# Two-layer transformer tower: softmax attention, Chebyshev linear attention, routed experts

A Trainium2 kernel in raw Bass, and a series of changes to it. Each change is traced through the code, then its result is given.

The kernel runs a tower of two layers over 2048 tokens: an embedding gather with softmax attention and routed experts, then Chebyshev-feature linear attention with a second set of experts. Each stage is an `nc.Block` that gives each engine it uses a program of its own, and counting semaphores order the hand-overs between them. Most activations are held in SBUF, among others in `mem.h`, `mem.xw` and a shared `mem.arena`, the query and key parts pass through DRAM `mem.qk_dram`, while all matmuls go through the eight PSUM banks of `mem.ps`. The router scatters token rows into DRAM `rows`, whose unused places hold pad rows written at the start. The expert stage walks those rows in 128-row tiles, with four slots for `xg`, `meta` and `y`, and the Pool adds each result tile into `acc` by an indirect DMA.

## The inputs

The reference program's inputs, by name, type and shape:

~~~text
x: int32 [2, 1024]
L0_tok_weight: float32 [50257, 256]
L0_tok_scales: float32 [50257, 2]
L0_attn_Wq: float32 [256, 256]
L0_attn_Wk: float32 [256, 256]
L0_attn_Wv: float32 [256, 256]
L0_attn_Wo: float32 [256, 256]
L0_attn_bo: float32 [256]
L0_ffn_gate_w: float32 [256, 8]
L0_ffn_gate_b: float32 [8]
L0_ffn_sw1: float32 [1, 256, 512]
L0_ffn_sb1: float32 [1, 512]
L0_ffn_sw2: float32 [1, 256, 256]
L0_ffn_sb2: float32 [1, 256]
L0_ffn_rw1: float32 [8, 256, 512]
L0_ffn_rb1: float32 [8, 512]
L0_ffn_rw2: float32 [8, 256, 256]
L0_ffn_rb2: float32 [8, 256]
L1_attn_w_in: float32 [768, 256]
L1_attn_w_out: float32 [256, 256]
L1_attn_beta: float32 [16, 11]
L1_ffn_gate_w: float32 [8, 256]
L1_ffn_gate_up_w: float32 [8, 2048, 256]
L1_ffn_down_w: float32 [8, 256, 1024]
~~~

## The kernel

This version passes the check below. Parts that the changes do not touch are left out, as marked.

~~~python
from contextlib import ExitStack
import numpy as np
import concourse.bass as bass
from concourse import mybir
F32 = mybir.dt.float32
BF16 = mybir.dt.bfloat16
I32 = mybir.dt.int32
U32 = mybir.dt.uint32
ALU = mybir.AluOpType
ACT = mybir.ActivationFunctionType
AX = mybir.AxisListType
P = 128
B, S, D = 2, 1024, 256
T = B * S
NT = T // P
KD = D // P
H, DH = 16, 16
HG = 4
NG = H // HG
NIT = B * NG
QT = S // P
N = 512
NE = 8
TOP_K = 2
NRT = (TOP_K * T) // P + NE - 1
F0, F1 = 256, 1024
M = 11
VOCAB = 50257
LN_EPS = 1e-5
DEN_EPS = 1e-8
C_W = D
C_ID = D + NE + 1
ROW = C_ID + 1
TRASH = P
Q_PARTS = (0, 0, 1, 1, 0, 2)
K_PARTS = (0, 1, 0, 1, 2, 0)
KROWS = 16 * len(Q_PARTS)
KMAX = KROWS + 3
K_IDENT = 0
K_TRI = K_IDENT + P
K_BLOCK = K_TRI + P
K_LT = K_BLOCK + P
K_J128 = K_LT + NE * NE
K_J = K_J128 + NT
K_PAD = K_J + NRT
K_TOK = K_PAD + ROW
K_ALL = K_TOK + NT
ARENA = 35840
class Arena:
    def __init__(self, tensor, at):
        self.tensor, self.at = tensor, at
    def take(self, words, parts=P):
        piece = self.tensor[0:parts, self.at:self.at + words]
        self.at += words
        assert self.at <= ARENA, self.at
        return piece
# ... lines 57 to 82 left out
def norm_apply(nc, mem, xn_ready):
    for i in range(NT):
        nc.vector.tensor_scalar(mem.xw[:, i, 0:D], mem.h[:, i, :], mem.mv[:, i, 0:1], mem.rstd[:, i:i + 1],
                                ALU.subtract, ALU.mult).then_inc(xn_ready, 1)
# ... lines 87 to 100 left out
def stage_embed_qkv(nc, mem, io, sem):
# ... lines 102 to 117 left out
    NP = 16
    with nc.Block() as block:
        @block.sync
        def _(sp):
            sp.dma_start(mem.ids[:, :], io["ids"]).then_inc(ids_in, 16)
            sp.dma_start(mem.const[:, :], io["const"]).then_inc(const_in, 16)
            sp.dma_start(wqk[:, 0, :, :], io["wq"]).then_inc(w_in, 16)
            sp.dma_start(wqk[:, 1, :, :], io["wk"]).then_inc(w_in, 16)
# ... lines 126 to 128 left out
            sp.wait_ge(const_in, 16)
            pad = mem.const[:, K_PAD:K_PAD + ROW]
            for rows, n in ((mem.rows0[T:, :], NRT), (mem.rows1, NRT)):
                sp.dma_start(rows.rearrange("(j p) c -> p j c", p=P),
                             pad[:, None, :].broadcast_to([P, n, ROW])).then_inc(mem.pads_in, 16)
            for n in range(NP):
                c, w, o = n // 4, (n // 2) % 2, n % 2
# ... lines 136 to 141 left out
            sp.wait_ge(w_in, 16 * 5)
            sp.wait_ge(mem.pads_in, 32)
        @block.gpsimd
        def _(pool):
            nc.gpsimd.memset(mem.KO[KROWS:KMAX, :, :, :], 1.0).then_inc(filled, 1)
            pool.wait_ge(filled, 1)
            nc.gpsimd.memset(mem.vst[:, :, :, :, DH:DH + 1], 1.0).then_inc(filled, 1)
            pool.wait_ge(filled, 2)
            nc.gpsimd.memset(mem.vst[:, :, :, :, DH + 1:32], 0.0).then_inc(filled, 1)
            pool.wait_ge(filled, 3)
            nc.gpsimd.memset(mem.MP[:, :, :], 0.0).then_inc(filled, 1)
            pool.wait_ge(ids_in, 16)
            for i in range(NT):
                nc.gpsimd.indirect_dma_start(
                    out=emb[:, i, :], out_offset=None, in_=io["tok"],
                    in_offset=bass.IndirectOffsetOnAxis(ap=mem.ids[:, i:i + 1].bitcast(U32), axis=0),
                    bounds_check=VOCAB - 1, oob_is_err=False).then_inc(gathered[i // 4], 16)
        @block.vector
        def _(dve):
            link = step_counter(dve, step)
            dve.wait_ge(const_in, 16)
            nc.vector.tensor_copy(mem.ident_bf[:, :], mem.ident)
            nc.vector.memset(mem.ones_bf[:, :], 1.0)
            nc.vector.memset(mem.zero_bf[:, :], 0.0)
            nc.vector.memset(mem.ones[:, :], 1.0)
            nc.vector.tensor_copy(mem.tri_bf[:, :], mem.const[:, K_TRI:K_TRI + P])
            for c in range(4):
                g = slice(4 * c, 4 * c + 4)
                dve.wait_ge(gathered[c], 64)
                nc.vector.tensor_scalar(sc2[:, g, :], emb[:, g, D:D + 2], 1e-8, 2.0, ALU.max, ALU.mult).then_inc(h_ready, 1)
                nc.vector.tensor_scalar(emb[:, g, 0:D], emb[:, g, 0:D], 0.0, 0.5, ALU.is_ge, ALU.subtract).then_inc(h_ready, 1)
                dve.wait_ge(h_ready, 3 * c + 2)
                nc.vector.tensor_tensor(
                    mem.h[:, g, :].rearrange("p i (g c) -> p i g c", g=2),
                    emb[:, g, 0:D].rearrange("p i (g c) -> p i g c", g=2),
                    sc2[:, g, :, None].broadcast_to([P, 4, 2, P]), ALU.mult).then_inc(h_ready, 1)
            def tile_of_h(i):
                if i % 4 == 0:
                    dve.wait_ge(h_ready, 3 * (i // 4) + 3)
# ... lines 181 to 245 left out
def stage_attention(nc, mem, sem):
# ... lines 247 to 254 left out
    UH = 2 * QT
    MH = HG * 4 * 2
    QO, KO = mem.QO, mem.KO
    def halves(it):
        return ((it, 0), (it, 1))
# ... lines 260 to 265 left out
    with nc.Block() as block:
        @block.sync
        def _(sp):
            def load(it):
                for w, X, PARTS in ((0, QO, Q_PARTS), (1, KO, K_PARTS)):
                    for j, part in enumerate(PARTS):
                        src = mem.qk_dram[w, part, it * 64:(it + 1) * 64, :].rearrange("(h d) t -> d h t", h=HG)
                        sp.dma_start(X[16 * j:16 * j + 16, it % 3, :, :], src).then_inc(qk_in[it % 3], 16)
# ... lines 274 to 294 left out
        @block.gpsimd
        def _(pool):
            def max_parts(G, qb):
                pool.wait_ge(nm_ready, G + 1)
                if not (type(G) is int and G < 2):
                    pool.wait_ge(mt_ready, G - 1)
                nm = mem.NM[:, qb, :]
                mp = mem.MP[:, qb:qb + 1, 0:48].rearrange("p o (a c) -> p o a c", a=3)
                nc.gpsimd.tensor_copy(mp[:, 0, 0, :], nm).then_inc(mp_step, 1)
                pool.wait_ge(mp_step, 4 * G + 1)
                nc.gpsimd.tensor_tensor(mem.mr[:, qb, :], nm, mp[:, 0, 0, :], ALU.subtract).then_inc(mp_step, 1)
                pool.wait_ge(mp_step, 4 * G + 2)
                nc.gpsimd.tensor_copy(mp[:, 0, 1, :], mem.mr[:, qb, :]).then_inc(mp_step, 1)
                pool.wait_ge(mp_step, 4 * G + 3)
                nc.gpsimd.tensor_tensor(mp[:, 0, 2, :], mem.mr[:, qb, :], mp[:, 0, 1, :],
                                        ALU.subtract).then_inc(mp_step, 1)
# ... lines 311 to 314 left out
            def body(it, s, last=False):
                if not last:
                    pool.wait_ge(pv_done, UH * (2 * it + 1))
                    stage_v(it + 1, (s + 1) % 3)
                    max_parts(2 * it + 2, 0)
                    max_parts(2 * it + 3, 1)
# ... lines 321 to 328 left out
        def _(act):
            def keep_rows(G, qb, bank):
                act.wait_ge(mt_ready, G + 1)
                if not (type(G) is int and G < 2):
                    act.wait_ge(row_out, 16 * (G - 1))
                nc.scalar.activation(mem.mTs[0:48, qb, :],
                                     mem.ps[0:48, bank, 0:64].bitcast(BF16), ACT.Copy).then_inc(mt_kept, 1)
            def keep_out(half, qb):
                act.wait_ge(pv_done, UH * (half + 1))
# ... lines 338 to 340 left out
            def body(it, s, last=False):
                for qb in (0, 1):
                    for u in range(UH):
                        U = 2 * UH * it + UH * qb + u
                        act.wait_ge(st_ready, U + 1)
                        if not (type(it) is int and U < 4):
                            act.wait_ge(pv_done, U - 3)
                        nc.scalar.activation(mem.e[:, u % 4, :], mem.ps[:, 2 * (u % 2):2 * (u % 2) + 2, :],
                                             ACT.Exp).then_inc(exp_done, 1)
                        if u == 1 and not (type(it) is int and it == 0 and qb == 0):
                            keep_out(2 * it + qb - 1, 1 - qb)
                        if u == 7:
                            if not (last and qb == 1) and not (type(it) is int and it == 0 and qb == 0):
                                keep_rows(2 * it + qb + 1, 1 - qb, 7 - qb)
# ... lines 355 to 359 left out
        def _(dve):
# ... lines 361 to 367 left out
            def negate_max(G, qb):
# ... lines 369 to 371 left out
                nc.vector.tensor_reduce(mem.NM[:, qb, :], mem.MX[:, qb, :, :, :].rearrange("p h q k -> p (h q) k"),
                                        AX.X, ALU.max, negate=True).then_inc(nm_ready, 1)
            def normalise(half, it, qb):
                dve.wait_ge(outT_ready, half + 1)
# ... lines 376 to 378 left out
                nc.vector.tensor_scalar(mem.den[:, :].rearrange("p (q h) -> p q h", q=4), o[:, :, :, DH],
                                        DEN_EPS, None, ALU.add).then_inc(norm_step, 1)
                dve.wait_ge(norm_step, 2 * half + 1)
                nc.vector.reciprocal(mem.den[:, :], mem.den[:, :]).then_inc(norm_step, 1)
# ... lines 383 to 389 left out
            def body(it, s, last=False):
                for qb in (0, 1):
                    first = type(it) is int and it == 0 and qb == 0
                    for u in range(UH):
                        if not last:
                            row_max(2 * it + 2 + qb, qb, 2 * u)
                            row_max(2 * it + 2 + qb, qb, 2 * u + 1)
                        if u == 1 and not first and not (last and qb == 1):
                            negate_max(2 * it + qb + 1, 1 - qb)
                        if u == 12 and not first:
                            normalise(2 * it + qb - 1, it if qb == 1 else it - 1, 1 - qb)
# ... lines 401 to 407 left out
        def _(pe):
            def score_block(G, qb, s, mb, first=False):
# ... lines 410 to 413 left out
                nc.tensor.matmul(mem.ps[:, 4 + mb % 2, :], QO[0:KROWS, s, hh, q0:q0 + P],
                                 KO[0:KROWS, s, hh, kh * N:(kh + 1) * N], start=True, stop=True).then_inc(ms_ready, 1)
            def turn_max(G, qb, bank):
                pe.wait_ge(mp_step, 4 * G + 4)
                nc.tensor.transpose(mem.ps[:, bank, 0:64].bitcast(BF16), mem.MP[:, qb, :],
                                    mem.ident_bf[:, :]).then_inc(mt_ready, 1)
# ... lines 420 to 427 left out
            def scores_t(it, s, qb, u, wait):
                U = 2 * UH * it + UH * qb + u
# ... lines 430 to 439 left out
            def times_v(it, s, qb, u):
                U = 2 * UH * it + UH * qb + u
# ... lines 442 to 448 left out
            def body(it, s, last=False):
                fixed0 = type(it) is int and it == 0
                for qb in (0, 1):
                    first = fixed0 and qb == 0
                    for u in range(UH):
                        if u < UH - 1:
                            scores_t(it, s, qb, u + 1, not (first and u == 0))
                        elif qb == 0:
                            scores_t(it, s, 1, 0, True)
                        elif not last:
                            scores_t(it + 1, (s + 1) % 3, 0, 0, True)
                        if not last:
                            if qb == 0 and u == 0:
                                pe.wait_ge(qk_in[(s + 1) % 3], slot_value(it, s))
                            score_block(2 * it + 2 + qb, qb, (s + 1) % 3, 2 * u)
                            score_block(2 * it + 2 + qb, qb, (s + 1) % 3, 2 * u + 1)
                        if u == 0:
                            if qb == 0:
                                pe.wait_ge(v_staged, it + 1)
                            if fixed0:
                                pe.wait_ge(mt_kept, qb + 1)
                            else:
                                pe.wait_ge(norm_done, 2 * it + qb - 1)
                        if u == 5 and not first and not (last and qb == 1):
                            pe.wait_ge(po_ready, 2 * it + qb)
                            turn_max(2 * it + qb + 1, 1 - qb, 7 - qb)
                        if u == 9 and not first:
                            turn_out(2 * it + qb - 1, None if (last and qb == 1) else 2 * it + qb + 1, 1 - qb)
                        times_v(it, s, qb, u)
# ... lines 478 to 502 left out
def add_projection(nc, dve, mem, projected, h_ready):
    for i in range(NT):
        dve.wait_ge(projected, 2 * (i // 2) + 2)
        nc.vector.tensor_tensor(mem.h[:, i, :], mem.ps[:, i // 2, (i % 2) * D:(i % 2 + 1) * D],
                                mem.h[:, i, :], ALU.add).then_inc(h_ready, 1)
def stage_router(nc, mem, io, sem, layer):
    t = f"c{layer}_"
# ... lines 510 to 523 left out
    with nc.Block() as block:
        @block.sync
        def _(sp):
# ... lines 527 to 534 left out
            sp.dma_start(acc[0:T, :].rearrange("(i p) c -> p i c", p=P), mem.h[:, :, :]).then_inc(stored, 16)
            sp.dma_start(acc[T:T + TRASH, :], mem.h[:, 0, :]).then_inc(stored, 16)
            if n_shared:
                sp.wait_ge(slots_ready, 1)
                sp.dma_start(rows[0:T, :].rearrange("(i p) c -> p i c", p=P), mem.xw[:, :, :]).then_inc(stored, 16)
            sp.wait_ge(stored, 48 if n_shared else 32)
        @block.gpsimd
        def _(pool):
            pool.wait_ge(slots_ready, 1)
            for k in range(TOP_K):
                for i in range(NT):
                    nc.gpsimd.indirect_dma_start(
                        out=rows, out_offset=bass.IndirectOffsetOnAxis(ap=mem.slots[:, k, i:i + 1].bitcast(U32), axis=0),
                        in_=mem.xw[:, i, :], in_offset=None,
                        bounds_check=(n_shared + NRT) * P - 1, oob_is_err=False).then_inc(sent, 16)
            pool.wait_ge(sent, 16 * TOP_K * NT)
        @block.scalar
        def _(act):
# ... lines 553 to 665 left out
        def _(pe):
# ... lines 667 to 681 left out
            pe.wait_ge(mask_ready, 1)
            nc.tensor.matmul(mem.ps[:, 1, 0:NT * NE], mem.zero_bf, mem.mask_bf, start=True, stop=False)
            for d in range(1, NT):
                nc.tensor.matmul(mem.ps[:, 1, d * NE:NT * NE], mem.ones_bf[:, :], mem.mask_bf[:, 0:(NT - d) * NE],
                                 start=False, stop=False, skip_group_check=True)
            nc.tensor.matmul(mem.ps[:, 1, 0:NT * NE], mem.tri_bf, mem.mask_bf, start=False, stop=True)
            for i in range(NT):
                ins = nc.tensor.matmul(mem.ps[:, 2, 0:NE], mem.ones_bf[:, :], mem.mask_bf[:, i * NE:(i + 1) * NE],
                                       start=(i == 0), stop=(i == NT - 1))
            ins.then_inc(counted, 1)
def stage_experts(nc, mem, io, sem, layer):
# ... lines 693 to 699 left out
    FT = F // P
    acc = mem.acc[layer]
    xg = a.take(4 * ROW).rearrange("p (s c) -> p s c", s=4)
    meta = a.take(4 * (ROW - D)).rearrange("p (s c) -> p s c", s=4)
    xgT = a.take(2 * D).rearrange("p (s k t) -> p s k t", s=2, k=KD)
    pre = a.take(2 * 2 * F0).rearrange("p (s f) -> p s f", s=2)
    g = a.take(2 * F).rearrange("p (s f) -> p s f", s=2)
    hact = a.take(2 * F).rearrange("p (s f) -> p s f", s=2)
    hT = a.take(2 * F).rearrange("p (s c t) -> p s c t", s=2, c=FT)
    y0 = a.take(2 * D).rearrange("p (s c) -> p s c", s=2)
    y = a.take(4 * D).rearrange("p (s c) -> p s c", s=4)
    if layer == 1:
        assert a.at <= mem.ring_at
    XT, GU = 0, (1, 2) if layer == 0 else (1, 3)
    HT, Y = (3, 4) if layer == 0 else (5, 7)
    loaded = [sem(f"{t}loaded{s}") for s in range(4)]
    xT_ps, xT_kept, gu_ps, pre_ready, g_ready, hact_ready, hT_ps, hT_kept, y_ps, y_step, y_ready, added, w_loaded = (
        sem(t + n) for n in ("xT_ps", "xT_kept", "gu", "pre", "g", "hact", "hT_ps", "hT_kept", "y_ps", "y_step",
                             "y", "added", "w_loaded"))
    meta_kept, h_back = sem(t + "meta"), sem(t + "h_back")
    Y1 = 1
    def steps(body, engine):
        for j in range(HEAD):
            body(j, j % 4)
        with engine.Fori(0, (n_tiles - 2 - HEAD) // 4) as r:
            for u in range(HEAD, HEAD + 4):
                body(4 * r + u, u % 4, r, u)
        for j in range(n_tiles - 2, n_tiles + 1):
            body(j, j % 4)
    HEAD = 5
    assert (n_tiles - 2 - HEAD) % 4 == 0
    def fixed(j):
        return type(j) is int
    with nc.Block() as block:
        @block.sync
        def _(sp):
            if layer == 1:
                sp.sem_inc(y_ps, Y1)
                for o in range(NE):
                    if o >= 2:
# ... lines 740 to 744 left out
                                 io["gu"][bass.ds(e, 1), :, :].rearrange("o p n -> (o p) n")).then_inc(w_loaded, 16)
                    sp.dma_start(mem.ring_dn[:, o % 2, :],
                                 io["dn"][bass.ds(e, 1), :, :].rearrange("o p n -> (o p) n")).then_inc(w_loaded, 16)
                    sp.wait_ge(w_loaded, 32 * (o + 1))
            else:
                sp.sem_inc(y_ps, Y1)
                sp.wait_ge(mem.experts_in, 64)
                sp.wait_ge(added, 16 * n_tiles)
                sp.dma_start(mem.h[:, :, :], acc[0:T, :].rearrange("(i p) c -> p i c", p=P)).then_inc(h_back, 16)
                sp.wait_ge(h_back, 16)
        @block.gpsimd
        def _(pool):
            def load(j, slot, row0):
                nc.gpsimd.dma_start(xg[:, slot, :], rows[row0, :]).then_inc(loaded[slot], 16)
            def body(j, s, r=None, u=None):
                if not fixed(j) or j + 4 < n_tiles:
                    row0 = j * P + 4 * P if fixed(j) else nc.gpsimd.snap(j * P + 4 * P)
                    pool.wait_ge(xT_kept, 2 * j + 2)
                    pool.wait_ge(meta_kept, j + 1)
                    load(j + 4, s, bass.ds(row0, P))
                if not fixed(j) or j >= 1:
                    pool.wait_ge(y_ready, j)
                    if not fixed(j) or j >= 2:
                        pool.wait_ge(added, 16 * j - 16)
                    pool.wait_ge(mem.pads_in, 32)
                    nc.gpsimd.indirect_dma_start(
                        out=acc, out_offset=bass.IndirectOffsetOnAxis(
                            ap=meta[:, (s - 1) % 4, C_ID - D:C_ID - D + 1].bitcast(U32), axis=0),
                        in_=y[:, (s - 1) % 4, :], in_offset=None, compute_op=ALU.add).then_inc(added, 16)
            for j in range(4):
                load(j, j, bass.ds(j * P, P))
            for j in range(HEAD):
                body(j, j % 4)
            n_loop = (n_tiles - 4 - HEAD) // 4
            with nc.gpsimd.Fori(0, n_loop) as r:
                for u in range(HEAD, HEAD + 4):
                    body(4 * r + u, u % 4, r, u)
            for j in range(4 * n_loop + HEAD, n_tiles + 1):
                body(j, j % 4)
            pool.wait_ge(added, 16 * n_tiles)
        @block.scalar
        def _(act):
            def body(j, s, r=None, u=None):
                p = s % 2
                if not fixed(j) or j < n_tiles - 1:
                    keep_rows(j + 1, (s + 1) % 4)
                if not fixed(j) or j >= 1:
                    act.wait_ge(hT_ps, j)
                    if not fixed(j) or j >= 3:
                        act.wait_ge(y_ps, j - 2 + Y1)
                    for q in range(0, FT, 4):
                        w = min(4, FT) * P
                        nc.scalar.activation(
                            hT[:, 1 - p, q:q + min(4, FT), :].rearrange("p c t -> p (c t)"),
                            mem.ps[:, HT + q // 4, 0:w], ACT.Copy).then_inc(hT_kept, 1)
                if not fixed(j) or j < n_tiles:
                    if not fixed(j) or j >= 2:
                        act.wait_ge(hact_ready, j - 1)
                    if layer == 0:
                        act.wait_ge(pre_ready, j + 1)
                        nc.scalar.activation(g[:, p, :], pre[:, p, 0:F], ACT.Silu).then_inc(g_ready, 1)
                    else:
                        act.wait_ge(gu_ps, j + 1)
                        for q in range(2):
                            ins = nc.scalar.activation(g[:, p, q * N:(q + 1) * N], mem.ps[:, GU[0] + q, :], ACT.Gelu)
                            ins.then_inc(g_ready, 1)
            def keep_rows(j, s):
# ... lines 812 to 814 left out
                if not fixed(j) or j >= 4:
                    act.wait_ge(added, 16 * j - 48)
                nc.scalar.activation(meta[:, s, 0:NE + 1], xg[:, s, D:C_ID], ACT.Copy).then_inc(xT_kept, 1)
                nc.scalar.activation(xgT[:, s % 2, :, :].rearrange("p k t -> p (k t)"),
                                     mem.ps[:, XT, 0:D], ACT.Copy).then_inc(xT_kept, 1)
# ... lines 820 to 822 left out
        def _(dve):
            if layer == 0:
                dve.wait_ge(mem.experts_in, 64)
            def keep_token(j, s):
                dve.wait_ge(loaded_value(j, s)[0], loaded_value(j, s)[1])
                if not fixed(j) or j >= 4:
                    dve.wait_ge(added, 16 * j - 48)
                nc.vector.tensor_copy(meta[:, s, NE + 1:NE + 2].bitcast(I32),
                                      xg[:, s, C_ID:C_ID + 1].bitcast(I32)).then_inc(meta_kept, 1)
            fill = {}
            def loaded_value(j, s):
# ... lines 834 to 836 left out
            def body(j, s, r=None, u=None):
                p = s % 2
                if r is not None:
                    fill[(s + 1) % 4] = 16 * (r + (u + 1) // 4 + 1)
                if not fixed(j) or j < n_tiles - 1:
                    keep_token(j + 1, (s + 1) % 4)
                if not fixed(j) or j < n_tiles:
                    dve.wait_ge(gu_ps, j + 1)
                    if not fixed(j) or j >= 2:
                        dve.wait_ge(hT_ps, j - 1)
                    if layer == 0:
                        e = nc.vector.value_load(mem.tab[0:1, 0, bass.ds(j, 1)], min_val=0, max_val=NE)
                        nc.vector.tensor_tensor(
                            pre[:, p, :], mem.ps[:, GU[p], :],
                            mem.b1[:, bass.ds(e, 1), :].rearrange("p o f -> p (o f)"), ALU.add).then_inc(pre_ready, 1)
                        dve.wait_ge(g_ready, j + 1)
                        nc.vector.tensor_tensor(hact[:, p, :], g[:, p, :], pre[:, p, F:2 * F],
                                                ALU.mult).then_inc(hact_ready, 1)
                    else:
                        dve.wait_ge(g_ready, 2 * j + 2)
                        nc.vector.tensor_tensor(hact[:, p, :], g[:, p, :],
                                                mem.ps[:, GU[1]:GU[1] + 2, :].rearrange("p a b -> p (a b)"),
                                                ALU.mult).then_inc(hact_ready, 1)
                if not fixed(j) or j >= 1:
                    v = (s - 1) % 4
                    e = nc.vector.value_load(mem.tab[0:1, 0, bass.ds(j - 1, 1)], min_val=0, max_val=NE)
                    dve.wait_ge(y_ps, j + Y1)
                    dve.wait_ge(xT_kept, 2 * j)
                    if not fixed(j) or j >= 5:
                        dve.wait_ge(added, 16 * j - 64)
                    src = mem.ps[:, Y, 0:D]
                    if layer == 0:
                        nc.vector.tensor_tensor(y0[:, 1 - p, :], src,
                                                mem.b2[:, bass.ds(e, 1), :].rearrange("p o f -> p (o f)"),
                                                ALU.add).then_inc(y_step, 1)
                        dve.wait_ge(y_step, j)
                        src = y0[:, 1 - p, :]
                    nc.vector.tensor_scalar(y[:, v, :], src, meta[:, v, bass.ds(e, 1)], None,
                                            ALU.mult).then_inc(y_ready, 1)
# ... lines 876 to 889 left out
            def body(j, s, r=None, u=None):
                p = s % 2
                if r is not None:
                    fill[(s + 1) % 4] = 16 * (r + (u + 1) // 4 + 1)
                if not fixed(j) or j < n_tiles - 1:
                    turn_rows(j + 1, (s + 1) % 4)
                if not fixed(j) or j < n_tiles:
                    pe.wait_ge(xT_kept, 2 * j + 2)
                    if layer == 0:
                        e = nc.tensor.value_load(mem.tab[0:1, 0, bass.ds(j, 1)], min_val=0, max_val=NE)
                        if not fixed(j) or j >= 2:
                            pe.wait_ge(pre_ready, j - 1)
                        w = mem.w1[:, bass.ds(e, 1), :].rearrange("p o (k f) -> p (o k) f", k=KD)
                        for k in range(KD):
                            ins = nc.tensor.matmul(mem.ps[:, GU[p], :], xgT[:, p, k, :], w[:, k, :],
                                                   start=(k == 0), stop=(k == KD - 1))
                    else:
                        o = nc.tensor.value_load(mem.tab[0:1, 2, bass.ds(j, 1)], min_val=0, max_val=1)
                        come = nc.tensor.value_load(mem.tab[0:1, 1, bass.ds(j, 1)], min_val=32, max_val=32 * NE)
                        pe.wait_ge(w_loaded, come)
                        if not fixed(j) or j >= 1:
                            pe.wait_ge(hact_ready, j)
                        w = mem.ring_gu[:, bass.ds(o, 1), :].rearrange("p o (k f) -> p (o k) f", k=KD)
                        for q in range(4):
                            for k in range(KD):
                                ins = nc.tensor.matmul(mem.ps[:, GU[0] + q, :], xgT[:, p, k, :],
                                                       w[:, k, q * N:(q + 1) * N], start=(k == 0), stop=(k == KD - 1))
                    ins.then_inc(gu_ps, 1)
                if not fixed(j) or j >= 1:
                    pe.wait_ge(hact_ready, j)
                    copies = max(1, FT // 4)
                    if not fixed(j) or j >= 2:
                        pe.wait_ge(hT_kept, copies * (j - 1))
                    for c in range(FT):
                        ins = nc.tensor.transpose(mem.ps[:, HT + c // 4, (c % 4) * P:(c % 4 + 1) * P],
                                                  hact[:, 1 - p, c * P:(c + 1) * P], mem.ident)
                    ins.then_inc(hT_ps, 1)
                    tab = 0 if layer == 0 else 2
                    e = nc.tensor.value_load(mem.tab[0:1, tab, bass.ds(j - 1, 1)], min_val=0, max_val=NE if layer == 0 else 1)
                    pe.wait_ge(hT_kept, copies * j)
                    if not fixed(j) or j >= 2:
                        pe.wait_ge(y_step if layer == 0 else y_ready, j - 1)
                    w2 = (mem.w2 if layer == 0 else mem.ring_dn)[:, bass.ds(e, 1), :]
                    w2 = w2.rearrange("p o (c n) -> p (o c) n", c=FT)
                    for c in range(FT):
                        ins = nc.tensor.matmul(mem.ps[:, Y, 0:D], hT[:, 1 - p, c, :], w2[:, c, :],
                                               start=(c == 0), stop=(c == FT - 1))
                    ins.then_inc(y_ps, 1)
            turn_rows(0, 0)
            steps(body, nc.tensor)
def stage_chebyshev(nc, mem, io, sem):
    a = Arena(mem.arena, 0)
    feat = a.take(7 * T).rearrange("p (b t) -> p b t", b=7)
    kq = a.take(KD * T).rearrange("p (o t) -> p o t", o=KD)
    kv = a.take(2 * M * B * P).rearrange("p (o m b c) -> p o m b c", o=2, m=M, b=B)
    w_in = a.take(KD * 3 * D).rearrange("p (k n) -> p k n", k=KD)
    mem.w_out = a.take(KD * D).rearrange("p (k n) -> p k n", k=KD)
    V1 = mem.xw
    BUF = {2: 0, 3: 1, 4: 2, 5: 3, 6: 4, 7: 5, 8: 6, 9: 4, 10: 5}
    w_ready, step, stats_done, means_done = (sem("e_" + n) for n in ("w", "step", "stats", "means"))
    var_ready, sd_ready, xn_ready, turned, xT_ready = (sem("e_" + n) for n in ("var", "sd", "xn", "turned", "xT"))
    kv_ps, kv_taken, q_ps, q_raw, q_taken, x_ready = (sem("e_" + n) for n in ("kv_ps", "kv_taken", "q_ps", "q_raw", "q_taken", "x"))
    square, f_step, f_ready, used, kv_kept, o_kept = (
        sem("e_" + n) for n in ("square", "f_step", "f", "used", "kv_kept", "o_kept"))
    def wait_used(engine, ps, m):
        if m in (9, 10):
            engine.wait_ge(used, 11 * ps + m - 3 + 1)
        elif ps:
            last = {6: 9, 7: 10}.get(m, m)
            engine.wait_ge(used, 11 * (ps - 1) + last + 1)
    with nc.Block() as block:
        @block.sync
        def _(sp):
            sp.dma_start(w_in, io["w_in"]).then_inc(w_ready, 16)
            sp.dma_start(mem.w_out, io["w_out"]).then_inc(w_ready, 16)
            sp.dma_start(mem.beta[:, :, :], io["beta"]).then_inc(w_ready, 16)
            sp.wait_ge(w_ready, 48)
        @block.scalar
        def _(act):
            norm_root(nc, act, mem, var_ready, sd_ready)
            keep_turned(nc, act, mem, turned, xT_ready)
            for i in range(NT):
                act.wait_ge(kv_ps, i + 1)
                nc.scalar.activation(V1[:, i, 0:D], mem.ps[:, i % 8, D:2 * D], ACT.Copy).then_inc(kv_taken, 1)
            for ps in range(4):
                if ps:
# ... lines 976 to 981 left out
                        elif ps == 2:
                            act.wait_ge(x_ready, NT + 8)
                        src = kq[:, ps % 2, :]
                    else:
                        act.wait_ge(f_ready, 9 * ps + half - 1)
                        src = feat[:, BUF[half], :]
                    wait_used(act, ps, m)
                    nc.scalar.activation(feat[:, BUF[m], :], src, ACT.Square).then_inc(square, 1)
        @block.vector
        def _(dve):
            link = step_counter(dve, step)
            norm_stats(nc, dve, link, mem, stats_done, means_done, lambda i: None, var_ready, sd_ready)
            norm_apply(nc, mem, xn_ready)
            dve.wait_ge(w_ready, 48)
            for i in range(NT):
                dve.wait_ge(kv_taken, i + 1)
                k_dst = kq[:, :, i * P:(i + 1) * P]
                nc.vector.tensor_scalar(k_dst, mem.ps[:, i % 8, 0:D].rearrange("p (o d) -> p o d", o=2), 0.25, 1.0,
                                        ALU.mult, ALU.min).then_inc(q_raw, 1)
                dve.wait_ge(q_raw, i + 1)
                nc.vector.tensor_scalar(k_dst, k_dst, -1.0, None, ALU.max).then_inc(x_ready, 1)
            def scale_sum(ps, m):
                dve.wait_ge(used, 11 * ps + m + 1)
                bank = m % 8
                nc.vector.scalar_tensor_tensor(
                    kv[:, ps, m, :, :], mem.ps[:, bank, 0:B * P].rearrange("p (b c) -> p b c", b=B),
                    mem.beta[:, ps, m:m + 1], mem.const[:, None, K_BLOCK:K_BLOCK + P].broadcast_to([P, B, P]),
                    ALU.mult, ALU.mult).then_inc(kv_kept, 1)
            for ps in range(4):
                if ps == 2:
                    dve.wait_ge(used, 22)
                    for n in range(8):
                        dve.wait_ge(q_ps, n + 1)
                        dst = kq[:, n // 4, (n % 4) * N:(n % 4 + 1) * N]
                        nc.vector.tensor_scalar(dst, mem.ps[:, n, :], 0.25, 1.0, ALU.mult, ALU.min).then_inc(q_raw, 1)
                        dve.wait_ge(q_raw, NT + n + 1)
                        nc.vector.tensor_scalar(dst, dst, -1.0, None, ALU.max).then_inc(x_ready, 1)
                x = kq[:, ps % 2, :]
                for m in range(2, M):
                    dst = feat[:, BUF[m], :]
                    if m % 2 == 0:
                        dve.wait_ge(square, 5 * ps + m // 2)
                        nc.vector.tensor_scalar(dst, dst, 2.0, -1.0, ALU.mult, ALU.add).then_inc(f_ready, 1)
                    else:
                        lo, hi = m // 2, m // 2 + 1
# ... lines 1027 to 1043 left out
        def _(pe):
# ... lines 1045 to 1048 left out
            for i in range(NT):
                if i >= 8:
                    pe.wait_ge(kv_taken, i - 7)
                    pe.wait_ge(x_ready, i - 7)
                for k in range(KD):
                    ins = nc.tensor.matmul(mem.ps[:, i % 8, :], mem.xT[:, k, i * P:(i + 1) * P], w_in[:, k, D:3 * D],
                                           start=(k == 0), stop=(k == KD - 1))
                ins.then_inc(kv_ps, 1)
            pe.wait_ge(kv_taken, NT)
            pe.wait_ge(x_ready, NT)
            for ps in range(2):
                for m in range(M):
                    n = 11 * ps + m
                    if m >= 8:
                        pe.wait_ge(kv_kept, n - 7)
                    elif ps == 1:
                        pe.wait_ge(kv_kept, m + 8 + 1 if m < 3 else m + 1)
                    if m >= 2:
                        pe.wait_ge(f_ready, 9 * ps + m - 1)
                    for i in range(NT):
                        lhs = mem.ones[:, 0:P] if m == 0 else (kq[:, ps, i * P:(i + 1) * P] if m == 1 else
                                                               feat[:, BUF[m], i * P:(i + 1) * P])
                        b = i // QT
                        ins = nc.tensor.matmul(mem.ps[:, m % 8, b * P:(b + 1) * P], lhs, V1[:, i, ps * P:(ps + 1) * P],
                                               start=(i % QT == 0), stop=(i % QT == QT - 1))
                    ins.then_inc(used, 1)
            pe.wait_ge(kv_kept, 22)
            for n in range(8):
                o, c = n // 4, n % 4
                for k in range(KD):
                    ins = nc.tensor.matmul(mem.ps[:, n, :], w_in[:, k, o * P:(o + 1) * P], mem.xT[:, k, c * N:(c + 1) * N],
                                           start=(k == 0), stop=(k == KD - 1))
                ins.then_inc(q_ps, 1)
            pe.wait_ge(x_ready, NT + 8)
            for ps in range(2, 4):
                o = ps - 2
                for m in range(M):
                    if m >= 2:
                        pe.wait_ge(f_ready, 9 * ps + m - 1)
                    for c in range(4):
                        rhs = (mem.ones[:, 0:N] if m == 0 else kq[:, o, c * N:(c + 1) * N] if m == 1 else
                               feat[:, BUF[m], c * N:(c + 1) * N])
                        ins = nc.tensor.matmul(mem.ps[:, 4 * o + c, :], kv[:, o, m, c // 2, :], rhs,
                                               start=(m == 0), stop=(m == M - 1))
                    ins.then_inc(used, 1)
            pe.wait_ge(o_kept, 8)
class Memory:
    pass
def build_tower(nc, io, out):
    with ExitStack() as ctx:
        def sb(name, shape, dt=F32):
            return ctx.enter_context(nc.sbuf_tensor(name, shape, dt))[(slice(None),) * len(shape)]
        def sem(name):
            return ctx.enter_context(nc.semaphore(name))
        mem = Memory()
        mem.ps = ctx.enter_context(nc.psum_tensor("banks", [P, 8, N], F32))[:, :, :]
        mem.h = sb("h", [P, NT, D])
        mem.xw = sb("xw", [P, NT, ROW])
        mem.xT = sb("xT", [P, KD, T])
        mem.arena = sb("arena", [P, ARENA])
        mem.const = sb("const", [P, K_ALL])
        mem.ident = mem.const[:, K_IDENT:K_IDENT + P]
        mem.ident_bf = sb("ident_bf", [P, P], BF16)
        mem.zero_bf = sb("zero_bf", [P, P], BF16)
        mem.ones_bf = sb("ones_bf", [P, P], BF16)
        mem.tri_bf = sb("tri_bf", [P, P], BF16)
        mem.ones = sb("ones", [P, N])
        mem.ids = sb("ids", [P, NT], I32)
        mem.bo = sb("bo", [P, D])
        wo = sb("wo_sb", [P, KD, D])
        mem.wo = wo[:, :, :]
        mem.gate = sb("gate", [P, KD, NE])
        mem.gate_b = sb("gate_b", [P, NE])
        mem.beta = sb("beta", [P, 2, M])
        mem.bn = sb("bn", [P, NT, 6])
        mem.mv = sb("mv", [P, NT, 2])
# ... lines 1125 to 1155 left out
        mem.tiles0_at = a.at
        mem.aoT_at = a.at
        mem.ring_at = ARENA - 2 * (KD * 2 * F1 + F1 // P * D)
        a = Arena(mem.arena, mem.ring_at)
        mem.ring_gu = a.take(2 * KD * 2 * F1).rearrange("p (s n) -> p s n", s=2)
        mem.ring_dn = a.take(2 * F1 // P * D).rearrange("p (s n) -> p s n", s=2)
        def dram(name, shape, dt=F32):
            return nc.dram_tensor(name, shape, dt, kind="Internal").ap()
# ... lines 1164 to 1166 left out
        mem.rows1 = dram("rows1", [NRT * P, ROW])
        mem.acc = (dram("acc0", [T + TRASH, D]), out)
        mem.pads_in, mem.experts_in = sem("pads_in"), sem("experts_in")
        stage_embed_qkv(nc, mem, io, sem)
        stage_attention(nc, mem, sem)
# ... lines 1172 to 1176 left out
def constants():
    p = np.arange(P)
    c = np.zeros((P, K_ALL), np.float32)
    c[:, K_IDENT:K_IDENT + P] = np.eye(P)
    c[:, K_TRI:K_TRI + P] = p[:, None] < p[None, :]
    c[:, K_BLOCK:K_BLOCK + P] = p[:, None] // DH == p[None, :] // DH
    e = np.arange(NE)
    c[:, K_LT:K_LT + NE * NE] = (e[None, :] < e[:, None]).reshape(1, -1)
    c[:, K_J128:K_J128 + NT] = P * np.arange(NT)
    c[:, K_J:K_J + NRT] = np.arange(NRT)
    c[:, K_PAD + C_ID] = (T + p).astype(np.int32).view(np.float32)
    c[:, K_TOK:K_TOK + NT] = P * np.arange(NT)[None, :] + p[:, None]
    return c
def kernel(**inputs):
    import concourse.bacc as bacc
    from concourse.bass_utils import run_bass_kernel_spmd
    x = {k: np.asarray(v) for k, v in inputs.items()}
    def halves(w):
        return w.reshape(-1, P, w.shape[-1]).transpose(1, 0, 2)
    def experts(w):
        return w.reshape(w.shape[0], -1, P, w.shape[-1]).transpose(0, 2, 1, 3).reshape(w.shape[0], P, -1)
    cat = np.concatenate
    arrays = {
        "ids": x["x"].reshape(NT, P).T,
        "tok": cat([x["L0_tok_weight"], x["L0_tok_scales"]], 1),
        "const": constants(),
        "wq": halves(x["L0_attn_Wq"].T), "wk": halves(x["L0_attn_Wk"].T), "wv": halves(x["L0_attn_Wv"].T),
        "wo": halves(x["L0_attn_Wo"].T), "bo": x["L0_attn_bo"],
        "gate0": halves(x["L0_ffn_gate_w"]), "gate_b": x["L0_ffn_gate_b"],
        "w1": experts(cat([x["L0_ffn_rw1"], x["L0_ffn_sw1"]])),
        "w2": experts(cat([x["L0_ffn_rw2"], x["L0_ffn_sw2"]])),
        "b1": cat([x["L0_ffn_rb1"], x["L0_ffn_sb1"]]),
        "b2": cat([x["L0_ffn_rb2"], x["L0_ffn_sb2"]]),
        "w_in": halves(x["L1_attn_w_in"].T), "w_out": halves(x["L1_attn_w_out"].T),
        "beta": np.repeat(x["L1_attn_beta"], DH, axis=0).reshape(2, P, M).transpose(1, 0, 2),
        "gate1": halves(x["L1_ffn_gate_w"].T),
        "gu": experts(x["L1_ffn_gate_up_w"].transpose(0, 2, 1)),
        "dn": experts(x["L1_ffn_down_w"].transpose(0, 2, 1)),
    }
    nc = bacc.Bacc("TRN2", target_bir_lowering=False, num_devices=1)
    io, feeds = {}, {}
    for name, a in arrays.items():
        a = np.ascontiguousarray(a)
        feeds["in_" + name] = a
        io[name] = nc.dram_tensor("in_" + name, a.shape, mybir.dt.from_np(a.dtype), kind="ExternalInput").ap()
    out = nc.dram_tensor("out_rows", (T + TRASH, D), F32, kind="ExternalOutput").ap()
    build_tower(nc, io, out)
    r = run_bass_kernel_spmd(nc, [feeds], core_ids=[0])
    return r.results[0]["out_rows"][0:T].reshape(B, S, D)
~~~

## The check

Each version is built for the chip and then run in the instruction-level simulator with its race detector on. The run must end, and the outputs must be finite and agree with the reference within bounds. A version can fail by a data race (a PSUM bank conflict among them), a semaphore race, a deadlock, NaN or inf, wrong values, a read of memory that it has not written, or a refusal by the build. The simulator fills memory that was never written with NaN and refuses most reads of bytes that still belong to an earlier tile.

## Change 1, to the kernel above

~~~diff
--- before.py
+++ after.py
@@ -716,7 +716,7 @@
     xT_ps, xT_kept, gu_ps, pre_ready, g_ready, hact_ready, hT_ps, hT_kept, y_ps, y_step, y_ready, added, w_loaded = (
         sem(t + n) for n in ("xT_ps", "xT_kept", "gu", "pre", "g", "hact", "hT_ps", "hT_kept", "y_ps", "y_step",
                              "y", "added", "w_loaded"))
-    meta_kept, h_back = sem(t + "meta"), sem(t + "h_back")
+    meta_kept, h_back, may_add = sem(t + "meta"), sem(t + "h_back"), sem(t + "may_add")
     Y1 = 1
     def steps(body, engine):
         for j in range(HEAD):
@@ -766,7 +766,6 @@
                     pool.wait_ge(y_ready, j)
                     if not fixed(j) or j >= 2:
                         pool.wait_ge(added, 16 * j - 16)
-                    pool.wait_ge(mem.pads_in, 32)
                     nc.gpsimd.indirect_dma_start(
                         out=acc, out_offset=bass.IndirectOffsetOnAxis(
                             ap=meta[:, (s - 1) % 4, C_ID - D:C_ID - D + 1].bitcast(U32), axis=0),
~~~

The change removes the Pool wait on `mem.pads_in` in front of the scatter-add into `acc` in `stage_experts` and allocates a semaphore `may_add` that nothing uses. Two things are to be checked: whether the pad rows have landed before `load` and the scatter-add use them by way of the waits that remain, and whether an allocated but unused `may_add` is accepted within the semaphore budget.

`stage_embed_qkv` writes the pads with two Sync DMAs, into `mem.rows0[T:, :]` and `mem.rows1`, each adding 16 to `mem.pads_in`, and Sync's program there ends on `sp.wait_ge(mem.pads_in, 32)`. Sync issues attention's loads, which raise `qk_in`, after that wait. PE waits on `qk_in[(s + 1) % 3]` and later raises `mt_ready` in `turn_max`; the Pool's `max_parts` waits on `mt_ready`. So the Pool is behind both pad writes before it enters `stage_experts`.

The deleted wait also stood behind loads 0 to 5, because `load` comes first in `body`. The scatter-add reads `y` and `meta` and adds into `acc`, and the pad DMAs write none of these. Its `y_ready` and `added` waits remain.

`sem(t + "may_add")` takes one semaphore per call, two for the two layers. The printed lines name about a hundred semaphores, of the 256 on the core, of which some are reserved. The diff gives `may_add` neither an increment nor a wait, so no engine can block on it.

Verdict: it passes the check.

Result: the version passed the check.

## Change 2, to the kernel above

~~~diff
--- before.py
+++ after.py
@@ -770,7 +770,8 @@
                     nc.gpsimd.indirect_dma_start(
                         out=acc, out_offset=bass.IndirectOffsetOnAxis(
                             ap=meta[:, (s - 1) % 4, C_ID - D:C_ID - D + 1].bitcast(U32), axis=0),
-                        in_=y[:, (s - 1) % 4, :], in_offset=None, compute_op=ALU.add).then_inc(added, 16)
+                        in_=y[:, (s - 1) % 4, :], in_offset=None, bounds_check=T + TRASH - 1, oob_is_err=True,
+                        compute_op=ALU.add).then_inc(added, 16)
             for j in range(4):
                 load(j, j, bass.ds(j * P, P))
             for j in range(HEAD):
~~~

The change gives the scatter-add into `acc` in `stage_experts` a bounds check of `T + TRASH - 1` with `oob_is_err=True`. Two things are to be checked: whether every row index that `meta` supplies, pad rows included, lies between 0 and `T + TRASH - 1`, and whether the build accepts `bounds_check` together with `compute_op=ALU.add` inside the Pool's `Fori` loop.

`keep_token` copies column `C_ID` of `xg` into `meta[:, s, NE + 1:NE + 2]` as `I32`, and `C_ID - D` is 9, the same column that the scatter-add reads. For pad rows, `constants` stores `T + p` there, which is 2048 to 2175. `T + TRASH - 1` is 2048 + 128 - 1 = 2175, so the highest pad index equals the bound. Token rows are numbered 0 to 2047. The bound is also the last row of `acc`, which has `T + TRASH` = 2176 rows, and the token numbers and the pad numbers both lie within that range. With `oob_is_err=True` there is nothing to report.

The bound is a plain Python constant and takes nothing from the `Fori` register. `bounds_check` already stands on the Pool's indirect scatter in `stage_router`, and `compute_op=ALU.add` already stands on this scatter. The DMA remains on the Pool queue, the one on which accumulation is allowed, and the waits in front and `.then_inc(added, 16)` are unchanged.

Verdict: it passes the check.

Result: the version passed the check.

## Change 3, on top of change 2

~~~diff
--- before.py
+++ after.py
@@ -942,9 +942,10 @@
     a = Arena(mem.arena, 0)
     feat = a.take(7 * T).rearrange("p (b t) -> p b t", b=7)
     kq = a.take(KD * T).rearrange("p (o t) -> p o t", o=KD)
-    kv = a.take(2 * M * B * P).rearrange("p (o m b c) -> p o m b c", o=2, m=M, b=B)
+    kv = a.take(2 * M * P).rearrange("p (o m c) -> p o m c", o=2, m=M)
     w_in = a.take(KD * 3 * D).rearrange("p (k n) -> p k n", k=KD)
     mem.w_out = a.take(KD * D).rearrange("p (k n) -> p k n", k=KD)
+    assert a.at <= mem.ring_at
     V1 = mem.xw
     BUF = {2: 0, 3: 1, 4: 2, 5: 3, 6: 4, 7: 5, 8: 6, 9: 4, 10: 5}
     w_ready, step, stats_done, means_done = (sem("e_" + n) for n in ("w", "step", "stats", "means"))
@@ -1004,10 +1005,8 @@
             def scale_sum(ps, m):
                 dve.wait_ge(used, 11 * ps + m + 1)
                 bank = m % 8
-                nc.vector.scalar_tensor_tensor(
-                    kv[:, ps, m, :, :], mem.ps[:, bank, 0:B * P].rearrange("p (b c) -> p b c", b=B),
-                    mem.beta[:, ps, m:m + 1], mem.const[:, None, K_BLOCK:K_BLOCK + P].broadcast_to([P, B, P]),
-                    ALU.mult, ALU.mult).then_inc(kv_kept, 1)
+                nc.vector.scalar_tensor_tensor(kv[:, ps, m, :], mem.ps[:, bank, 0:P], mem.beta[:, ps, m:m + 1],
+                                               mem.const[:, K_BLOCK:K_BLOCK + P], ALU.mult, ALU.mult).then_inc(kv_kept, 1)
             for ps in range(4):
                 if ps == 2:
                     dve.wait_ge(used, 22)
@@ -1069,9 +1068,8 @@
                     for i in range(NT):
                         lhs = mem.ones[:, 0:P] if m == 0 else (kq[:, ps, i * P:(i + 1) * P] if m == 1 else
                                                                feat[:, BUF[m], i * P:(i + 1) * P])
-                        b = i // QT
-                        ins = nc.tensor.matmul(mem.ps[:, m % 8, b * P:(b + 1) * P], lhs, V1[:, i, ps * P:(ps + 1) * P],
-                                               start=(i % QT == 0), stop=(i % QT == QT - 1))
+                        ins = nc.tensor.matmul(mem.ps[:, m % 8, 0:P], lhs, V1[:, i, ps * P:(ps + 1) * P],
+                                               start=(i == 0), stop=(i == NT - 1))
                     ins.then_inc(used, 1)
             pe.wait_ge(kv_kept, 22)
             for n in range(8):
@@ -1089,7 +1087,7 @@
                     for c in range(4):
                         rhs = (mem.ones[:, 0:N] if m == 0 else kq[:, o, c * N:(c + 1) * N] if m == 1 else
                                feat[:, BUF[m], c * N:(c + 1) * N])
-                        ins = nc.tensor.matmul(mem.ps[:, 4 * o + c, :], kv[:, o, m, c // 2, :], rhs,
+                        ins = nc.tensor.matmul(mem.ps[:, 4 * o + c, :], kv[:, o, m, :], rhs,
                                                start=(m == 0), stop=(m == M - 1))
                     ins.then_inc(used, 1)
             pe.wait_ge(o_kept, 8)
@@ -1198,7 +1196,7 @@
         return w.reshape(w.shape[0], -1, P, w.shape[-1]).transpose(0, 2, 1, 3).reshape(w.shape[0], P, -1)
     cat = np.concatenate
     arrays = {
-        "ids": x["x"].reshape(NT, P).T,
+        "ids": x["x"].reshape(NT, P).T.astype(np.int32),
         "tok": cat([x["L0_tok_weight"], x["L0_tok_scales"]], 1),
         "const": constants(),
         "wq": halves(x["L0_attn_Wq"].T), "wk": halves(x["L0_attn_Wk"].T), "wv": halves(x["L0_attn_Wv"].T),
~~~

The change drops the batch dimension of `kv` in `stage_chebyshev`, accumulates each feature's product over all `NT` tiles, asserts the arena's end, and casts `ids` to int32. Two things are to be checked: whether one `kv` summed over both batches is what each batch's rows of the output need, and whether the shrunken arena layout ends at or below `mem.ring_at`.

In the version it starts from, `b = i // QT` with `QT` = 8 sends tiles 0 to 7 to columns 0 to 127 of bank `m % 8` and tiles 8 to 15 to columns 128 to 255. The result is one key-value product per batch, and the output matmul picks it with `kv[:, o, m, c // 2, :]`, where `c` counts groups of 512 tokens.

Here all 16 tiles go to `mem.ps[:, m % 8, 0:P]` with `start=(i == 0), stop=(i == NT - 1)`. `scale_sum` stores that one sum in `kv[:, ps, m, :]`, and all four groups `c` multiply by it. Eight of the 16 tiles summed for any row belong to the other sequence. For `m == 0` the features are ones, so `V1` is summed over 2048 rows where 1024 are meant, and the other ten orders mix likewise.

The arena holds: 14336 + 4096 + 2816 + 1536 + 512 = 23296 words, and `mem.ring_at` is 35840 - 12288 = 23552. The `ids` cast keeps every index. Each batch's attention output contains the other batch's keys and values.

Verdict: it gives wrong values.

Result: the version gave wrong values.

~~~text
output 0 (2, 1024, 256): relative error 9.151e-01 (under 2e-2 is asked for); farthest at (1, 607, 210): -6347.5791015625 for -3053.89404296875
~~~
